# A change to a kernel

A Trainium2 kernel in Tile for eight cores. Each change is traced through the code before it is run; then its result is given, and at the end why.

## The inputs

From the reference program:

~~~python
kernel_name = 'mk_sandwich_d1_jaxref_r8_e15035'
~~~

The reference program's inputs, by name, type and shape, before any split over the cores:

~~~text
L0_attn_x: bfloat16 [4, 1024, 128]
L0_attn_wq: bfloat16 [1024, 128]
L0_attn_wk: bfloat16 [1024, 128]
L0_attn_wv: bfloat16 [1024, 128]
L0_attn_wo: bfloat16 [128, 1024]
L0_ffn_lin0_w: bfloat16 [128, 128]
L0_ffn_lin0_b: bfloat16 [128]
L0_ffn_swi1_w1: bfloat16 [128, 128]
L0_ffn_swi1_b1: bfloat16 [128]
L0_ffn_swi1_w2: bfloat16 [128, 128]
L0_ffn_swi1_b2: bfloat16 [128]
L0_ffn_gate_w: bfloat16 [8, 128]
L0_ffn_exp_w1: bfloat16 [8, 128, 128]
L0_ffn_exp_w3: bfloat16 [8, 128, 128]
L0_ffn_exp_w2: bfloat16 [8, 128, 128]
L0_ffn_sh_w1: bfloat16 [128, 256]
L0_ffn_sh_w3: bfloat16 [128, 256]
L0_ffn_sh_w2: bfloat16 [256, 128]
L0_ffn_lin1_w: bfloat16 [128, 128]
L0_ffn_lin1_b: bfloat16 [128]
L0_ffn_swi2_w1: bfloat16 [128, 128]
L0_ffn_swi2_b1: bfloat16 [128]
L0_ffn_swi2_w2: bfloat16 [128, 128]
L0_ffn_swi2_b2: bfloat16 [128]
~~~

## The kernel

This version passes the check below. Parts that the changes do not touch are left out, as marked.

~~~python
import numpy as np
import ml_dtypes
import concourse.bass as bass
from concourse import mybir
BF = mybir.dt.bfloat16
F32 = mybir.dt.float32
ALU = mybir.AluOpType
ACTF = mybir.ActivationFunctionType
GROUP = [list(range(8))]
PSUM = bass.MemoryType.PSUM
EPS = 1e-5
def input_shard_spec():
# ... lines 13 to 19 left out
def _tables():
    T, hd = 1024, 64
    inv = (1.0 / 10000.0 ** (np.arange(0, hd, 2, dtype=np.float32) / hd)).astype(np.float32)
    fr = np.outer(np.arange(T, dtype=np.float32), inv)
    cos = np.cos(fr).T.astype(np.float32)
    sin = np.sin(fr).T.astype(np.float32)
    cos = np.tile(cos, (4, 1)).astype(ml_dtypes.bfloat16)
    sin = np.tile(sin, (4, 1)).astype(ml_dtypes.bfloat16)
    ident = np.eye(128, dtype=np.float32)
    perm = np.zeros((128, 128), np.float32)
    for p in range(128):
# ... lines 31 to 37 stand in the diff
    "add": [1, 1] + [0] * 14,
    "vp": [0] * 8,
    "ot": [0] * 12,
# ... lines 41 to 46 stand in the diff
        self.pool, self.shape, self.dt, self.name = pool, shape, dt, name
        self.tag, self.bufs, self.real, self.avail = tag, bufs, real, avail
        self.writer = None
        self.readers = []
        self.pending = 0
        self.slotted = False
    def __getitem__(self, idx):
        if self.real is None:
# ... lines 55 to 59 left out
            self.real = self.pool.tile(list(self.shape), self.dt, name=self.name, **kw)
        return self.real[idx]
class Plan:
    GAP = {"PE": 190.0, "DVE": 150.0, "ACT": 200.0, "POOL": 120.0, "CC": 100.0}
# ... lines 64 to 74 stand in the diff
            if t.writer is not None:
                o["deps"].add(t.writer)
            o["deps"].update(t.readers)
        o["deps"].discard(o["n"])
        for t in o["r"]:
            t.readers.append(o["n"])
        for t in o["w"]:
            t.writer, t.readers = o["n"], []
        for t in set(o["r"] + o["w"]):
            t.pending += 1
        self.ops.append(o)
        return o["n"]
    def schedule(self):
        ops = self.ops
# ... lines 89 to 109 left out
        order = []
        mode = 0
        while len(order) < len(ops):
            best = None
            for e in engines:
                cand = []
                for o in ready[e]:
                    t = max(t_ready[o["n"]], free[e]) + (108.0 if e == "PE" and o["mode"] != mode else 0.0)
                    ok = True
                    for x in o["w"]:
                        if x.tag and not x.slotted and x.real is None:
                            heap = slots.setdefault(x.tag, [0.0] * x.bufs)
                            if not heap:
                                ok = False
                                break
                            t = max(t, min(heap))
# ... lines 126 to 132 stand in the diff
                        best = (key, o)
            assert best is not None, "no instruction can start"
            (t, _), o = best
            e = o["eng"]
            ready[e].remove(o)
            for x in o["w"]:
                if x.tag and not x.slotted and x.real is None:
                    x.slotted = True
                    slots[x.tag].remove(min(slots[x.tag]))
            o["start"], o["end"] = t, t + o["dur"]
            if e == "PE":
                mode = o["mode"]
            free[e] = o["end"]
            for x in set(o["r"] + o["w"]):
                x.pending -= 1
                x.last = max(getattr(x, "last", 0.0), o["end"] + self.GAP[e])
                if not x.pending and x.slotted:
                    slots[x.tag].append(x.last)
            order.append(o)
            for u in users[o["n"]]:
# ... lines 153 to 159 stand in the diff
    return 68 + 1.042 * n
def dv2(n):
    return 68 + 0.521 * n
def ac(n):
    return 52 + 0.833 * n
def kernel(tc, ins, outs):
# ... lines 166 to 172 left out
    consts_d = nc.inline_tensor(consts_np, "const_tab")
    plan = Plan()
    plan.rank = K["rank"][3]
    op = plan.op
    sb = tc.tile_pool(name="sb", bufs=1)
    wk_pool = tc.tile_pool(name="wk", bufs=2)
    ps = tc.tile_pool(name="ps", bufs=2, space=PSUM)
    with sb as sb, wk_pool as wk, ps as ps:
        def S_tile():
            return LTile(ps, [128, 2, 512], F32, "S", tag="S", bufs=2)
        def O_tile(shape=(128, 512), dt=F32):
            return LTile(ps, list(shape), dt, "O", tag="O", bufs=4)
        def SB(shape, dt, name):
            return LTile(sb, shape, dt, name)
        def WK(shape, dt, name, bufs, tag=None):
            return LTile(wk, shape, dt, name, tag=tag or name, bufs=bufs)
        def loaded(shape, dt, name, avail):
            t = sb.tile(list(shape), dt, name=name)
            return LTile(sb, shape, dt, name, real=t, avail=avail)
        x_h = [loaded([128, 4, 128], BF, f"x_h{h}", 2200 + 3300 * h) for h in range(2)]
        wraw = {nm: loaded([128, 4, 128], BF, nm + "_raw", av)
                for nm, av in (("wk", 2600), ("wq", 3900), ("wv", 5000))}
        def xload(h):
            nc.sync.dma_start(out=x_h[h][:],
                              in_=xin[0, 512 * h:512 * h + 512, :].rearrange("(p n) d -> p n d", n=4))
# ... lines 198 to 203 stand in the diff
        sinH = [loaded([128, 512], BF, f"sin{h}", 4400 + 2000 * h) for h in range(2)]
        xload(0)
        wload("wk", nc.scalar)
        nc.sync.dma_start(out=con1[:], in_=consts_d[:, 0:256])
        wload("wq", nc.sync)
        nc.sync.dma_start(out=sinH[0][:], in_=sin_d[:, 0:512])
        nc.sync.dma_start(out=cosH[0][:], in_=cos_d[:, 0:512])
        wload("wv", nc.sync)
# ... lines 212 to 217 stand in the diff
        nc.sync.dma_start(out=wo_raw[:], in_=ins["L0_attn_wo"][:, :])
        fw = {}
        for nm in ("lin0_w", "swi1_w1", "swi1_w2", "lin1_w", "swi2_w1", "swi2_w2"):
            w = sb.tile([128, 128], BF, name=nm)
            nc.sync.dma_start(out=w[:], in_=ins["L0_ffn_" + nm][:, :])
            fw[nm] = w
        for nm in ("exp_w1", "exp_w3", "exp_w2"):
            w = sb.tile([128, 8, 128], BF, name=nm)
            nc.sync.dma_start(out=w[:], in_=ins["L0_ffn_" + nm][:, :, :].rearrange("e d h -> d e h"))
            fw[nm] = w
        for nm in ("sh_w1", "sh_w3"):
            w = sb.tile([128, 256], BF, name=nm)
            nc.sync.dma_start(out=w[:], in_=ins["L0_ffn_" + nm][:, :])
            fw[nm] = w
# ... lines 232 to 237 left out
        for i, nm in enumerate(("lin0_b", "swi1_b1", "swi1_b2", "lin1_b")):
            nc.sync.dma_start(out=bias_bf[i:i + 1, :], in_=ins["L0_ffn_" + nm][:].rearrange("(o d) -> o d", o=1))
        biasB = sb.tile([128, 2, 128], BF, name="biasB")
        for i, nm in enumerate(("swi2_b1", "swi2_b2")):
            nc.sync.dma_start(out=biasB[:, i, :], in_=ins["L0_ffn_" + nm][:].partition_broadcast(128))
        inv128 = sb.tile([128, 128], BF, name="inv128")
        neghalf = sb.tile([128, 8], F32, name="neghalf")
        nc.gpsimd.memset(neghalf[:], -0.5)
        Vr = sb.tile([128, 8, 8, 65], BF, name="V")
        nc.gpsimd.memset(Vr[:, :, :, 64:65], 1.0)
        Vt = [LTile(None, None, None, None, real=Vr) for n in range(8)]
# ... lines 249 to 254 left out
        def transpose(o, i):
            nc.tensor.transpose(o, i, ident)
        xn = [[SB([128, 128], BF, f"xn{h}_{n}") for n in range(4)] for h in range(2)]
        xnT = [SB([128, 512], BF, f"xnT{h}") for h in range(2)]
        def ln_half(h):
            st = [SB([128, 6], F32, f"st{h}_{n}") for n in range(4)]
            mv = [SB([128, 2, 2], F32, f"mv{h}{g}") for g in range(2)]
            std = [SB([128, 2], F32, f"std{h}{g}") for g in range(2)]
            rstd = [SB([128, 2], F32, f"rstd{h}{g}") for g in range(2)]
            for g in range(2):
                for n in (2 * g, 2 * g + 1):
                    op("DVE", 202, [x_h[h]], [st[n]], lambda n=n: nc.vector.bn_stats(st[n][:], x_h[h][:, n, :]))
                def aggr(g=g):
                    for n in range(2):
                        nc.vector.bn_aggr(mv[g][:, n, :], st[2 * g + n][:])
                op("DVE", 150, st[2 * g:2 * g + 2], [mv[g]], aggr)
                op("POOL", 178, [mv[g]], [std[g]], lambda g=g: nc.gpsimd.tensor_scalar(
                    std[g][:], mv[g][:, :, 1], EPS, None, ALU.add))
# ... lines 273 to 281 stand in the diff
            op("DVE", 598, [tp], [xnT[h]], lambda: nc.vector.tensor_copy(
                xnT[h][:].rearrange("c (p n) -> c n p", n=4), tp[:]))
        wT = {}
        def wprep(nm):
            for kind in (("R", "T") if nm != "wv" else ("T",)):
                t = SB([128, 512], BF, nm + kind)
                tp = O_tile([128, 4, 128], F32 if kind == "R" else BF)
                def mm(tp=tp, kind=kind):
                    for j in range(4):
                        if kind == "R":
                            nc.tensor.matmul(tp[:, j, :], wraw[nm][:, j, :], perm, start=True, stop=True)
                        else:
                            transpose(tp[:, j, :], wraw[nm][:, j, :])
                op("PE", 320, [wraw[nm], con1], [tp], mm)
                op("ACT", 478, [tp], [t], lambda t=t, tp=tp: nc.scalar.copy(
                    t[:].rearrange("c (p n) -> c n p", n=4), tp[:]))
# ... lines 298 to 304 stand in the diff
            t1 = WK([128, 512], BF, "t1", 3)
            t2 = WK([128, 512], BF, "t2", 3)
            cs, sn, xt = cosH[h], sinH[h], xnT[h]
            wr, wt = wT[nm + "R"], wT[nm + "T"]
            op("PE", 263, [wr, xt], [b], lambda: nc.tensor.matmul(
                b[:], wr[:, 128 * p:128 * p + 128], xt[:], start=True, stop=True))
            op("PE", 263, [wt, xt], [a], lambda: nc.tensor.matmul(
                a[:], wt[:, 128 * p:128 * p + 128], xt[:], start=True, stop=True))
            if act_b:
# ... lines 314 to 320 stand in the diff
            if add_eng == "DVE":
                op("DVE", 335, [t1, t2], [d], lambda: nc.vector.tensor_tensor(d[:], t1[:], t2[:], ALU.add))
            else:
                op("POOL", 1105, [t1, t2], [d], lambda: nc.gpsimd.tensor_tensor(d[:], t1[:], t2[:], ALU.add))
        def vproj(n):
            a = O_tile()
            xt = xnT[n // 4]
            o = 128 * (n % 4)
            op("PE", 263, [xt, wT["wvT"]], [a], lambda: nc.tensor.matmul(
                a[:], xt[:, o:o + 128], wT["wvT"][:], start=True, stop=True))
            if K["vp"][n]:
                op("DVE", 602, [a], [Vt[n]], lambda: nc.vector.tensor_copy(
                    Vr[:, n, :, 0:64], a[:].rearrange("p (h d) -> p h d", h=8)))
            else:
                op("ACT", 478, [a], [Vt[n]], lambda: nc.scalar.copy(
                    Vr[:, n, :, 0:64], a[:].rearrange("p (h d) -> p h d", h=8)))
        CH = [(0, 512), (512, 256), (768, 256)]
        rl_all = sb.tile([128, 64], F32, name="rl_all")
        woT = SB([128, 4, 128], BF, "woT")
        Pt = {}
        def score_groups(q0, w):
            blocks = [(kb, q0, w) for kb in range(q0 // 128)]
            blocks += [(q0 // 128 + j, q0 + 128 * j, w - 128 * j) for j in range(w // 128)]
            groups = []
            for kb, qs, n in blocks:
                for g in groups:
                    used = g[-1][0] + g[-1][3]
                    if used + n <= 512:
                        g.append((used, kb, qs, n))
                        break
                else:
                    groups.append([(0, kb, qs, n)])
            return groups
        def scores(c, p):
            cq0, cw = CH[c]
            for gi, g in enumerate(score_groups(cq0, cw)):
                s = S_tile()
                pt = WK([128, 2, 512], BF, "P", 3, tag=f"P{gi}")
# ... lines 359 to 365 stand in the diff
                        for h in range(2):
                            nc.tensor.matmul(
# ... lines 368 to 379 stand in the diff
                    Pt[c, p, kb] = (pt, o, qs)
        OT = {}
        rl_at = [0]
        def pv(c, p):
            cq0, cw = CH[c]
            nq = cw // 128
# ... lines 386 to 407 stand in the diff
                op("DVE", 90, [o], [rl], lambda o=o, rv=rv: nc.vector.reciprocal(rv, o[:, :, :, 64]))
                op("DVE", 335, [o, rl], [osb], lambda o=o, rv=rv, i0=i0: nc.vector.tensor_tensor(
                    osb[:, i0:i0 + 2, :, :], o[:, :, :, 0:64],
                    rv.unsqueeze(3).broadcast_to([128, 2, 2, 64]), ALU.mult))
            tp = O_tile([128, 512], BF)
# ... lines 413 to 415 left out
            op("PE", 70 * nq, [osb], [tp], tr)
            ot = WK([128, 512], BF, "ot", 2, tag=f"ot{p}")
            if K["ot"][4 * c + p]:
                op("ACT", ac(cw), [tp], [ot], lambda: nc.scalar.copy(ot[:, 0:cw], tp[:, 0:cw]))
            else:
                op("DVE", dv2(cw), [tp], [ot], lambda: nc.vector.tensor_copy(ot[:, 0:cw], tp[:, 0:cw]))
            OT[c, p] = ot
        arecv = {}
        def wo_exchange(c):
            cq0, cw = CH[c]
            nt = cw // 8
            a = O_tile()
            ots = [OT[c, p] for p in range(4)]
            for p in range(4):
                op("PE", 0.52 * cw, [ots[p], woT], [a], lambda p=p: nc.tensor.matmul(
                    a[:, 0:cw], woT[:, p, :], ots[p][:, 0:cw], start=(p == 0), stop=(p == 3)))
            s = SB([128, 8, nt], BF, f"asend{c}")
            r = SB([128, 8, nt], BF, f"arecv{c}")
            op("DVE", dv(cw), [a], [s], lambda: nc.vector.tensor_copy(
                s[:], a[:, 0:cw].rearrange("p (t s) -> p s t", s=8)))
            def send():
                s[:], r[:]
                with tc.collective(replica_groups=GROUP, shared_outs=[r[:]], sems=1) as cc:
                    (recv,) = cc.sems
# ... lines 440 to 446 stand in the diff
            xr = SB([128, 8, 128], BF, "xr")
            def send():
                with tc.collective(replica_groups=GROUP, shared_outs=[xr[:]], sems=1) as cc:
                    (recv,) = cc.sems
                    inc = cc.remote_dma_broadcast_einops(
                        xr[:], x_2[:], remote_sem=recv, rearrange="R p S f -> S p R f")
                    cc.wait_inc(recv, inc, acquire=[xr[:]])
                xrv = xr[:].rearrange("p (j par two) d -> p j par two d", par=2, two=2)
                for par in range(2):
                    nc.sync.dma_start(out=xres[0][64 * par:64 * par + 64, :, :], in_=xrv[0:64, :, par, 0, :])
# ... lines 457 to 463 stand in the diff
        def ffn_prep():
            tp = O_tile([128, 512], BF)
            def tr():
                for pp in range(4):
                    transpose(tp[:, 128 * pp:128 * pp + 128], wo_raw[:, 128 * pp:128 * pp + 128])
            op("PE", 280, [wo_raw, con1], [tp], tr)
            op("DVE", 331, [tp], [woT], lambda: nc.vector.tensor_copy(woT[:].rearrange("p a b -> p (a b)"), tp[:]))
            tpb = O_tile([128, 512], BF)
            def tr2():
                nc.tensor.transpose(tpb[:, 0:8], gate_raw[:], ident[0:8, 0:8])
                nc.tensor.transpose(tpb[:, 8:12], bias_bf[:], ident[0:4, 0:4])
# ... lines 475 to 481 stand in the diff
            cq0, cw_ = CH[c]
            nj = cw_ // 256
            NT = 128 * nj
            nt = cw_ // 8
            nb = 4 // nj
            EPT = 512 // NT
# ... lines 488 to 513 stand in the diff
                    op("DVE", dv(W), [u, s], [dst], lambda: nc.vector.scalar_tensor_tensor(
                        dst[:], s[:], 0.5, u[:, 0:W], ALU.mult, ALU.mult))
            def stats(src, nm):
                s6 = F([128, nj, 6], F32, "s6" + nm)
                m2 = F([128, nj, 2], F32, "m2" + nm)
                rs = F([128, nj], F32, "rs" + nm)
                v = F([128, nj], F32, "v" + nm)
                def st():
                    for j in range(nj):
                        nc.vector.bn_stats(s6[:, j, :], src[:, 128 * j:128 * j + 128])
                def ag():
                    for j in range(nj):
                        nc.vector.bn_aggr(m2[:, j, :], s6[:, j, :])
                op("DVE", 202 * nj, [src], [s6], st)
                op("DVE", 75 * nj, [s6], [m2], ag)
                op("POOL", 175, [m2], [v], lambda: nc.gpsimd.tensor_scalar(v[:], m2[:, :, 1], EPS, None, ALU.add))
                op("POOL", 340 + 165 * nj, [v], [rs], lambda: nc.gpsimd.tensor_tensor(
                    rs[:], v[:], neghalf[:, 0:nj], ALU.pow))
                return m2, rs
# ... lines 533 to 540 left out
            op("PE", 70 * 2 * nb * nj, [r], [ap], gather, mode=2 + nj)
            m2, rs = stats(ap, "a")
            x1 = F([128, NT], F32, "x1")
            def resid():
                for j in range(nj):
                    sl = slice(128 * j, 128 * j + 128)
# ... lines 547 to 553 stand in the diff
                    sl = slice(128 * j, 128 * j + 128)
                    nc.vector.tensor_scalar(
                        xb[:, sl], x1[:, sl], m2b[:, j, 0:1], rsb[:, j:j + 1], ALU.subtract, ALU.mult)
            op("DVE", 140 * nj, [x1, m2b, rsb], [xb], norm)
            tp = O_tile([128, 512], BF)
            def tr():
                for j in range(nj):
                    transpose(tp[:, 128 * j:128 * j + 128], xb[:, 128 * j:128 * j + 128])
# ... lines 562 to 579 stand in the diff
                    nc.tensor.matmul(gl[:, j, :], h1[:, 128 * j:128 * j + 128], gateT[:], start=True, stop=True)
            op("PE", 60 * nj, [h1, gateT], [gl], gmm)
            cw = F([128, nj, 8], BF, "cw")
            top = F([128, nj, 8], F32, "top")
            hd = F([128, nj], F32, "hd")
# ... lines 585 to 588 left out
            op("DVE", 70, [top], [hd], lambda: nc.vector.tensor_scalar_mul(hd[:], top[:, :, 0], -0.5))
            th = F([128, nj, 8], F32, "th")
# ... lines 591 to 595 left out
            op("DVE", 73, [th], [den], lambda: nc.vector.tensor_scalar(den[:], th[:], -1.0, 1.0, ALU.mult, ALU.add))
# ... lines 597 to 599 left out
            op("DVE", 77, [th, rden], [ex], lambda: nc.vector.scalar_tensor_tensor(
                ex[:], th[:], 1.0, rden[:], ALU.add, ALU.mult))
            em = F([128, nj, 8], F32, "em")
            sm = F([128, nj], F32, "sm")
            def emask():
                for j in range(nj):
                    nc.vector.scalar_tensor_tensor(
                        em[:, j, :], gl[:, j, :], top[:, j, 3:4], ex[:, j, :], ALU.is_ge, ALU.mult,
                        accum_out=sm[:, j:j + 1])
# ... lines 609 to 611 left out
            op("DVE", 77, [em, rsm], [cw], lambda: nc.vector.tensor_tensor(
                cw[:], em[:], rsm[:].unsqueeze(2).broadcast_to([128, nj, 8]), ALU.mult))
            mms = []
            hus = []
            for it in range(8 // EPT + 1):
                shared = it == 0
                ne = min(EPT, 2) if shared else EPT
                W = ne * NT
                if hot:
                    S = S_tile()
                    g = u = S
                else:
                    g, u = O_tile(), O_tile()
                def gum(which, t, it=it, shared=shared, ne=ne):
                    wn = ("sh_w1", "sh_w3") if shared else ("exp_w1", "exp_w3")
                    for ee in range(ne):
                        e = EPT * (it - 1) + ee
                        w = fw[wn[which]][:, 128 * ee:128 * ee + 128] if shared else fw[wn[which]][:, e, :]
                        o = t[:, which, NT * ee:NT * ee + NT] if hot else t[:, NT * ee:NT * ee + NT]
                        nc.tensor.matmul(o, w, h1[:], start=True, stop=True)
                op("PE", ne * (10 + 0.52 * NT), [h1], [g], lambda g=g, f=gum: f(0, g))
                op("PE", ne * (10 + 0.52 * NT), [h1], [u], lambda u=u, f=gum: f(1, u))
                hu = F([128, W], BF, f"hu{it}")
                if hot:
                    s = F([128, W], BF, f"s{it}")
# ... lines 637 to 643 stand in the diff
            yT = O_tile([128, NT])
            nm = 8 + 2
            at = [0]
            def acc(w2, src, lo):
                first, last = at[0] == 0, at[0] == nm - 1
                at[0] += 1
                op("PE", 0.52 * NT + 5, [src], [yT], lambda: nc.tensor.matmul(
                    yT[:], w2, src[:, lo:lo + NT], start=first, stop=last))
            for ee in range(2):
                acc(fw["sh_w2"][:, ee, :], hus[0], NT * ee)
            for it in range(1, 8 // EPT + 1):
                cb = O_tile([128, EPT, NT])
                def cbm(cb=cb, it=it):
                    for ee in range(EPT):
                        e = EPT * (it - 1) + ee
                        for j in range(nj):
                            nc.tensor.matmul(
# ... lines 661 to 689 stand in the diff
            ob = F([128, NT], BF, "ob")
            yf = F([128, NT], F32, "yf")
            def fnorm():
                for j in range(nj):
                    sl = slice(128 * j, 128 * j + 128)
                    nc.vector.tensor_scalar(yf[:, sl], f[:, sl], m2c[:, j, 0:1], rsc[:, j:j + 1], ALU.subtract, ALU.mult)
            op("DVE", 140 * nj, [f, m2c, rsc], [yf], fnorm)
            op("DVE", 68 + 1.042 * NT, [yf, x1], [ob], lambda: nc.vector.tensor_tensor(ob[:], yf[:], x1[:], ALU.add))
            def finish():
                ogs = [sb.tile([128, 8, 128], BF, name=f"og{c}_{j}") for j in range(nj)]
                with tc.collective(replica_groups=GROUP, shared_outs=[o[:] for o in ogs], sems=1) as cc:
                    (recv,) = cc.sems
                    inc = 0
                    for j in range(nj):
                        inc += cc.remote_dma_broadcast_einops(
                            ogs[j][:], ob[:, 128 * j:128 * j + 128], remote_sem=recv, repeat="R p f -> S p R f")
                    cc.wait_inc(recv, inc, acquire=[o[:] for o in ogs])
                for j in range(nj):
                    for b in range(nb):
                        eng = nc.scalar if tail and b % 2 else nc.sync
                        eng.dma_start(
# ... lines 711 to 744 stand in the diff
                if pp == 3:
                    wo_exchange(pc)
                    if not K["silu"][pc]:
                        plan.rank = K["rank"][pc]
                        ffn(pc)
                        plan.rank = K["rank"][3]
        last = Pt[2, 3, 7][0]
        op("ACT", 1283 + 94, [last], [warm[1]], lambda: nc.scalar.activation(warm[1][:], last[:, 0, 0:1], ACTF.Silu))
        pv(*order[-1])
        wo_exchange(2)
        for c in range(3):
            if K["silu"][c]:
                plan.rank = K["rank"][c]
# ... lines 758 to 762 left out
~~~

## The check

Each version is built for the chip and then run in the instruction-level simulator with its race detector on. The run must end, and the outputs must be finite and agree with the reference within bounds. A version can fail by a data race, a semaphore race, a deadlock, NaN or inf, wrong values, a read of memory that it has not written, or a refusal by the build. The simulator fills memory that was never written with NaN and refuses most reads of bytes that still belong to an earlier tile. Tile gives a tile its slot at its first write; tiles of one tag take their slots in the order in which the code first writes them, while other ready work may be reordered; a deadlock over slots is found when the kernel is built.

## Change 1, to the kernel above

~~~diff
--- before.py
+++ after.py
@@ -31,7 +31,14 @@
         if p % 16 < 8:
             perm[p + 8, p] = -1.0
             perm[p, p + 8] = 1.0
-    consts = np.concatenate([ident, perm], axis=1).astype(ml_dtypes.bfloat16)
+    r = np.arange(64)[:, None]
+    m = np.arange(128)[None, :]
+    parts = []
+    for lo in (0, 64):
+        sel = (m == r + lo).astype(np.float32)
+        val = np.where(m < r + lo, -3.0e38, 0.0).astype(np.float32)
+        parts += [np.tile(sel, (2, 1)), np.tile(val, (2, 1))]
+    consts = np.concatenate([ident, perm] + parts, axis=1).astype(ml_dtypes.bfloat16)
     return cos, sin, consts
 K = {
     "ab": [1, 1] * 4 + [0, 0] * 4,
@@ -41,6 +48,13 @@
     "silu": [0, 1, 1],
     "rank": [3.0, 2.0, 0.0, 1.0],
     "tol": 100.0,
+    "mask": [0] * 12,
+    "look": [1] * 8,
+    "vpos": [0, 0, 0, 0, 3, 3, 3, 3],
+    "shift": {},
+    "hc": [0] * 6,
+    "t2": [0] * 16,
+    "lnp": [0],
 }
 class LTile:
     def __init__(self, pool, shape, dt, name, tag=None, bufs=None, real=None, avail=0.0):
@@ -64,11 +78,15 @@
     SELF = {"PE": 0.0, "DVE": 125.0, "ACT": 130.0, "POOL": 100.0, "CC": 0.0}
     def __init__(self):
         self.ops = []
+        self.kinds = set()
         self.rank = 0.0
-    def op(self, eng, dur, r, w, fn, lag=0.0, mode=0):
-        o = dict(eng=eng, dur=dur, mode=mode, fn=fn, r=list(r), w=list(w), deps=set(), n=len(self.ops),
-                 prio=(self.rank, len(self.ops)), lag=lag)
+    def op(self, eng, dur, r, w, fn, lag=0.0, mode=0, ahead=0.0, rank=None):
+        kind = eng + "." + fn.__qualname__.split("<locals>.", 1)[-1].replace("<locals>.", "")
+        self.kinds.add(kind)
+        o = dict(eng=eng, dur=dur, mode=mode, ahead=ahead, fn=fn, r=list(r), w=list(w), deps=set(), n=len(self.ops),
+                 prio=(self.rank if rank is None else rank, len(self.ops) + K["shift"].get(kind, 0)), lag=lag)
         for t in o["r"]:
+            assert t.writer is not None or t.real is not None, t.name
             if t.writer is not None:
                 o["deps"].add(t.writer)
         for t in o["w"]:
@@ -126,7 +144,7 @@
                     if ok:
                         cand.append((t, o["prio"], o))
                 for t, prio, o in cand:
-                    if any(p2[0] < prio[0] and t2 < t + o["dur"] - K["tol"] for t2, p2, _ in cand):
+                    if any(p2[0] == 0.0 < prio[0] and t2 < t + o["dur"] - K["tol"] for t2, p2, _ in cand):
                         continue
                     key = (t, prio)
                     if best is None or key < best[0]:
@@ -153,7 +171,7 @@
                 left[u] -= 1
                 if not left[u]:
                     arm(ops[u])
-        order.sort(key=lambda o: (o["start"], o["prio"]))
+        order.sort(key=lambda o: (o["start"] - o["ahead"], o["prio"]))
         self.makespan = max(o["end"] + o["lag"] for o in ops)
         return order
 def dv(n):
@@ -198,6 +216,7 @@
         def wload(nm, eng):
             eng.dma_start(out=wraw[nm][:], in_=ins["L0_attn_" + nm][:, :].rearrange("(p n) c -> p n c", n=4))
         con1 = loaded([128, 256], BF, "con1", 2900)
+        con2 = loaded([128, 512], BF, "con2", 7000)
         ident = con1[:, 0:128]
         perm = con1[:, 128:256]
         cosH = [loaded([128, 512], BF, f"cos{h}", 4800 + 2000 * h) for h in range(2)]
@@ -212,6 +231,7 @@
         xload(1)
         nc.sync.dma_start(out=cosH[1][:], in_=cos_d[:, 512:1024])
         nc.sync.dma_start(out=sinH[1][:], in_=sin_d[:, 512:1024])
+        nc.sync.dma_start(out=con2[:], in_=consts_d[:, 256:768])
         x_2 = loaded([128, 8, 128], BF, "x_2", 9000)
         nc.sync.dma_start(out=x_2[:], in_=xin[0, :, :].rearrange("(p n) d -> p n d", n=8))
         wo_raw = loaded([128, 512], BF, "wo_raw", 9000)
@@ -273,9 +293,12 @@
                 op("POOL", 664, [std[g]], [rstd[g]], lambda g=g: nc.gpsimd.tensor_tensor(
                     rstd[g][:], std[g][:], neghalf[:, 0:2], ALU.pow))
             for n in range(4):
-                op("DVE", 223, [x_h[h], mv[n // 2], rstd[n // 2]], [xn[h][n]], lambda n=n: nc.vector.tensor_scalar(
-                    xn[h][n][:], x_h[h][:, n, :], mv[n // 2][:, n % 2, 0:1], rstd[n // 2][:, n % 2:n % 2 + 1],
-                    ALU.subtract, ALU.mult))
+                on_pool = h == 1 and K["lnp"][0] and n % 2
+                eng = nc.gpsimd if on_pool else nc.vector
+                op("POOL" if on_pool else "DVE", 492 if on_pool else 223, [x_h[h], mv[n // 2], rstd[n // 2]], [xn[h][n]],
+                   lambda n=n, eng=eng: eng.tensor_scalar(
+                       xn[h][n][:], x_h[h][:, n, :], mv[n // 2][:, n % 2, 0:1], rstd[n // 2][:, n % 2:n % 2 + 1],
+                       ALU.subtract, ALU.mult))
             tp = O_tile([128, 4, 128], BF)
             for j in range(4):
                 op("PE", 70, [xn[h][j], con1], [tp], lambda j=j: transpose(tp[:, j, :], xn[h][j][:]))
@@ -298,7 +321,7 @@
                 wT[nm + kind] = t
         kT = [[SB([128, 512], BF, f"kT{p}_{h}") for h in range(2)] for p in range(4)]
         qT = [[SB([128, 512], BF, f"qT{p}_{h}") for h in range(2)] for p in range(4)]
-        def rope(dst, nm, p, h, add_eng, act_b):
+        def rope(dst, nm, p, h, add_eng, act_b, t2_pool):
             a = O_tile()
             b = O_tile()
             d = dst[p][h]
@@ -314,7 +337,10 @@
                 tb = WK([128, 512], BF, "tb", 3)
                 op("ACT", 478, [b], [tb], lambda: nc.scalar.copy(tb[:], b[:]))
                 op("DVE", 602, [a, cs], [t1], lambda: nc.vector.tensor_tensor(t1[:], a[:], cs[:], ALU.mult))
-                op("DVE", 335, [tb, sn], [t2], lambda: nc.vector.tensor_tensor(t2[:], tb[:], sn[:], ALU.mult))
+                if t2_pool:
+                    op("POOL", 1105, [tb, sn], [t2], lambda: nc.gpsimd.tensor_tensor(t2[:], tb[:], sn[:], ALU.mult))
+                else:
+                    op("DVE", 335, [tb, sn], [t2], lambda: nc.vector.tensor_tensor(t2[:], tb[:], sn[:], ALU.mult))
             else:
                 op("DVE", 602, [b, sn], [t2], lambda: nc.vector.tensor_tensor(t2[:], b[:], sn[:], ALU.mult))
                 op("DVE", 602, [a, cs], [t1], lambda: nc.vector.tensor_tensor(t1[:], a[:], cs[:], ALU.mult))
@@ -359,7 +385,8 @@
                 width = max(o + n for (o, _, _, n) in g)
                 q = qT[p][cq0 // 512]
                 ks = {kT[p][kb // 4] for (_, kb, _, _) in g}
-                cost = sum(20 + 0.513 * n for (_, kb, _, n) in g)
+                on_pe = K["mask"][4 * c + p]
+                cost = sum(20 + 0.513 * n + (100 if on_pe and kb * 128 >= cq0 else 0) for (_, kb, _, n) in g)
                 def mm(s=s, g=g, q=q):
                     for (o, kb, qs, n) in g:
                         kk = kT[p][kb // 4]
@@ -368,12 +395,21 @@
                                 s[:, h, o:o + n],
                                 kk[64 * h:64 * h + 64, 128 * (kb % 4):128 * (kb % 4) + 128],
                                 q[64 * h:64 * h + 64, qs % 512:qs % 512 + n],
-                                start=True, stop=True)
-                op("PE", cost, [q] + list(ks), [s], mm, mode=1)
+                                start=True, stop=not (on_pe and kb * 128 >= cq0))
+                        if on_pe and kb * 128 >= cq0:
+                            for j, wd in ((0, 64), (1, 128)):
+                                for h in range(2):
+                                    rows = slice(64 * h, 64 * h + 64)
+                                    nc.tensor.matmul(
+                                        s[:, h, o:o + wd],
+                                        con2[rows, 256 * j:128 + 256 * j],
+                                        con2[rows, 128 + 256 * j:128 + 256 * j + wd],
+                                        start=False, stop=(j == 1))
+                op("PE", cost, [q] + ([con2] if on_pe else []) + list(ks), [s], mm, mode=1)
                 op("ACT", ac(2 * width), [s], [pt], lambda s=s, pt=pt, width=width: nc.scalar.activation(
                     pt[:, :, 0:width], s[:, :, 0:width], ACTF.Exp, scale=0.125))
                 for (o, kb, qs, n) in g:
-                    if kb * 128 >= cq0:
+                    if kb * 128 >= cq0 and not on_pe:
                         op("POOL", 351, [pt], [pt], lambda pt=pt, o=o: nc.gpsimd.affine_select(
                             pt[:, :, o:o + 128], pt[:, :, o:o + 128], [[0, 2], [1, 128]], ALU.is_ge, 0.0,
                             base=0, channel_multiplier=-1))
@@ -386,22 +422,32 @@
             osb = WK([128, 4, 2, 64], BF, "osb", 3)
             for i0 in range(0, nq, 2):
                 o = O_tile([128, 2, 2, 65])
-                need, cnt = [], 0
+                tiles = []
                 for i in range(i0, i0 + 2):
-                    nk = cq0 // 128 + i + 1
-                    cnt += nk
-                    need += [Pt[c, p, kb][0] for kb in range(nk)] + [Vt[kb] for kb in range(nk)]
-                def mm(o=o, i0=i0):
+                    for kb in range(cq0 // 128 + i + 1):
+                        if Pt[c, p, kb][0] not in tiles:
+                            tiles.append(Pt[c, p, kb][0])
+                parts = [tiles[:-1], tiles[-1:]] if p == 3 and len(tiles) > 1 else [tiles]
+                done = set()
+                for part in parts:
+                    blocks = []
                     for h in range(2):
                         for i in range(i0, i0 + 2):
                             nk = cq0 // 128 + i + 1
-                            for kb in range(nk):
-                                pt, off, qs = Pt[c, p, kb]
-                                col = off + cq0 + 128 * i - qs
-                                nc.tensor.matmul(
-                                    o[:, i - i0, h, :], pt[:, h, col:col + 128], Vr[:, kb, 2 * p + h, :],
-                                    start=(kb == 0), stop=(kb == nk - 1))
-                op("PE", 34 * 2 * cnt, list(set(need)), [o], mm)
+                            mine = [kb for kb in range(nk) if Pt[c, p, kb][0] in part]
+                            for kb in mine:
+                                blocks.append((h, i, kb, not done, False))
+                                done.add((h, i))
+                    if part[-1] is tiles[-1]:
+                        blocks[-1] = blocks[-1][:4] + (True,)
+                    def mm(o=o, i0=i0, blocks=blocks):
+                        for h, i, kb, first, last in blocks:
+                            pt, off, qs = Pt[c, p, kb]
+                            col = off + cq0 + 128 * i - qs
+                            nc.tensor.matmul(
+                                o[:, i - i0, h, :], pt[:, h, col:col + 128], Vr[:, kb, 2 * p + h, :],
+                                start=first, stop=last)
+                    op("PE", 34 * len(blocks), list(part) + [Vt[kb] for kb in sorted({b[2] for b in blocks})], [o], mm)
                 rl = SB([128, 1], F32, "rl_dep")
                 rv = rl_all[:, rl_at[0]:rl_at[0] + 4].rearrange("p (i h) -> p i h", i=2)
                 rl_at[0] += 4
@@ -440,7 +486,7 @@
                     inc = cc.remote_dma_broadcast_einops(
                         r[:], s[:], remote_sem=recv, rearrange="R p S f -> S p R f")
                     cc.wait_inc(recv, inc, acquire=[r[:]])
-            op("CC", 100, [s], [r], send, lag=2400 + 2.5 * cw)
+            op("POOL", 500, [s], [r], send, lag=1900 + 2.5 * cw)
             arecv[c] = r
         xres = [SB([128, 2, 128], BF, "xresA"), SB([128, 1, 128], BF, "xresB"), SB([128, 1, 128], BF, "xresC")]
         def x_exchange():
@@ -457,7 +503,19 @@
                 for ci, p0 in ((1, 64), (2, 96)):
                     for b in range(4):
                         nc.sync.dma_start(out=xres[ci][32 * b:32 * b + 32, 0, :], in_=xr[p0:p0 + 32, 2 * b, :])
-            op("CC", 100, [x_2], xres, send, lag=12000)
+            op("POOL", 1200, [x_2], xres, send, lag=12000)
+        xstat = {}
+        def x_stats(c):
+            s6 = SB([128, 6], F32, f"xs6{c}")
+            m2 = SB([128, 1, 2], F32, f"xm2{c}")
+            vxe = SB([128, 1], F32, f"vxe{c}")
+            op("DVE", 202, [xres[c]], [s6], lambda: nc.vector.bn_stats(s6[:], xres[c][:, 0, :]))
+            op("DVE", 75, [s6], [m2], lambda: nc.vector.bn_aggr(m2[:, 0, :], s6[:]))
+            op("DVE", 70, [m2], [vxe], lambda: nc.vector.tensor_scalar_add(vxe[:], m2[:, 0, 1:2], EPS))
+            xstat[c] = (m2, vxe)
+        fold = {nm: SB([128, 128], BF, nm + "F") for nm in ("swi1_w1", "swi1_w2", "swi2_w1", "swi2_w2")}
+        biasF = SB([128, 2], F32, "biasF")
+        biasC = SB([128, 4], BF, "biasC")
         gateT = SB([128, 8], BF, "gateT")
         biasT = SB([128, 4], F32, "biasT")
         bhalf = SB([128, 1], F32, "bhalf")
@@ -475,7 +533,30 @@
             op("PE", 100, [gate_raw, bias_bf, con1], [tpb], tr2)
             op("DVE", 70, [tpb], [gateT], lambda: nc.vector.tensor_copy(gateT[:], tpb[:, 0:8]))
             op("DVE", 70, [tpb], [biasT], lambda: nc.vector.tensor_copy(biasT[:], tpb[:, 8:12]))
-            op("DVE", 70, [biasT], [bhalf], lambda: nc.vector.tensor_scalar_mul(bhalf[:], biasT[:, 1:2], 0.5))
+            op("DVE", 70, [tpb], [biasC], lambda: nc.vector.tensor_copy(biasC[:], tpb[:, 8:12]))
+            tl = O_tile([128, 2, 128], BF)
+            def tr3():
+                transpose(tl[:, 0, :], fw["lin0_w"][:])
+                transpose(tl[:, 1, :], fw["lin1_w"][:])
+            op("PE", 140, [con1, wo_raw], [tl], tr3)
+            linT = SB([128, 2, 128], BF, "linT")
+            op("ACT", 265, [tl], [linT], lambda: nc.scalar.copy(linT[:], tl[:]))
+            tf = O_tile([128, 512])
+            def prod():
+                for i, nm in enumerate(fold):
+                    nc.tensor.matmul(tf[:, 128 * i:128 * i + 128], linT[:, i // 2, :], fw[nm][:], start=True, stop=True)
+            op("PE", 270, [linT], [tf], prod)
+            for i, nm in enumerate(fold):
+                op("ACT", 159, [tf], [fold[nm]], lambda i=i, nm=nm: nc.scalar.copy(
+                    fold[nm][:], tf[:, 128 * i:128 * i + 128]))
+            tb2 = O_tile([128, 2])
+            def bprod():
+                for i, nm in enumerate(("swi1_w1", "swi1_w2")):
+                    nc.tensor.matmul(tb2[:, i:i + 1], fw[nm][:], biasC[:, 0:1], start=True, stop=True)
+            op("PE", 70, [biasC], [tb2], bprod)
+            op("DVE", 70, [tb2, biasT], [biasF], lambda: nc.vector.tensor_tensor(
+                biasF[:], tb2[:], biasT[:, 1:3], ALU.add))
+            op("DVE", 70, [biasF], [bhalf], lambda: nc.vector.tensor_scalar_mul(bhalf[:], biasF[:, 0:1], 0.5))
         def ffn(c):
             tail = c == 2
             hot = K["silu"][c]
@@ -488,26 +569,26 @@
             r = arecv[c]
             def F(shape, dt, name):
                 return SB(shape, dt, f"{name}_{c}")
-            def silu_mul(dst, W, nm, g, u, bg=None, bu=None):
+            def silu_mul(dst, W, nm, g, u, biased=False, rank=None):
                 s = F([128, W], BF, "s" + nm)
-                gd = [g] + ([biasT, bhalf] if bg else [])
+                gd = [g] + ([biasF, bhalf] if biased else [])
                 if hot:
                     op("ACT", ac(W), gd + [warm[1]], [s], lambda: nc.scalar.activation(
-                        s[:], g[:, 0:W], ACTF.Silu, **(dict(bias=bg[0]) if bg else {})))
+                        s[:], g[:, 0:W], ACTF.Silu, **(dict(bias=biasF[:, 0:1]) if biased else {})))
                 else:
                     t = F([128, W], BF, "t" + nm)
                     op("ACT", ac(W), gd, [t], lambda: nc.scalar.activation(
-                        t[:], g[:, 0:W], ACTF.Tanh, scale=0.5, **(dict(bias=bg[1]) if bg else {})))
+                        t[:], g[:, 0:W], ACTF.Tanh, scale=0.5, **(dict(bias=bhalf[:, 0:1]) if biased else {})))
                     gb = g
-                    if bg:
+                    if biased:
                         gb = F([128, W], F32, "gb" + nm)
                         op("DVE", dv(W), gd, [gb], lambda: nc.vector.tensor_scalar(
-                            gb[:], g[:, 0:W], bg[0], 0.5, ALU.add, ALU.mult))
+                            gb[:], g[:, 0:W], biasF[:, 0:1], 0.5, ALU.add, ALU.mult))
                     op("DVE", dv(W), [t, gb], [s], lambda: nc.vector.scalar_tensor_tensor(
                         s[:], t[:], 1.0, gb[:, 0:W], ALU.add, ALU.mult))
-                if bu is not None:
-                    op("DVE", dv(W), [u, s, biasT], [dst], lambda: nc.vector.scalar_tensor_tensor(
-                        dst[:], u[:, 0:W], bu, s[:], ALU.add, ALU.mult))
+                if biased:
+                    op("DVE", dv(W), [u, s, biasF], [dst], lambda: nc.vector.scalar_tensor_tensor(
+                        dst[:], u[:, 0:W], biasF[:, 1:2], s[:], ALU.add, ALU.mult))
                 elif hot:
                     op("DVE", dv(W), [u, s], [dst], lambda: nc.vector.tensor_tensor(dst[:], s[:], u[:, 0:W], ALU.mult))
                 else:
@@ -547,7 +628,23 @@
                     nc.vector.scalar_tensor_tensor(
                         x1[:, sl], ap[:, sl], rs[:, j:j + 1], xres[c][:, j, :], ALU.mult, ALU.add)
             op("DVE", 202 * nj, [ap, rs, xres[c]], [x1], resid)
-            m2b, rsb = stats(x1, "b")
+            if nj > 1:
+                m2b, rsb = stats(x1, "b")
+            else:
+                m2b, vxe = xstat[c]
+                cov = F([128, 1], F32, "cov")
+                junk = F([128, NT], F32, "junk")
+                w1 = F([128, 1], F32, "w1")
+                w2_ = F([128, 1], F32, "w2_")
+                rsb = F([128, 1], F32, "rsb")
+                op("DVE", 202, [ap, xres[c]], [cov, junk], lambda: nc.vector.scalar_tensor_tensor(
+                    junk[:], ap[:], 2.0 / 128.0, xres[c][:, 0, :], ALU.mult, ALU.mult, accum_out=cov[:]))
+                op("POOL", 175, [m2, rs, cov], [w1], lambda: nc.gpsimd.tensor_scalar(
+                    w1[:], m2[:, 0, 1:2], rs[:, 0:1], cov[:, 0:1], ALU.mult, ALU.add))
+                op("POOL", 175, [w1, rs, vxe], [w2_], lambda: nc.gpsimd.tensor_scalar(
+                    w2_[:], w1[:], rs[:, 0:1], vxe[:, 0:1], ALU.mult, ALU.add))
+                op("POOL", 505, [w2_], [rsb], lambda: nc.gpsimd.tensor_tensor(
+                    rsb[:], w2_[:], neghalf[:, 0:1], ALU.pow))
             xb = F([128, NT], BF, "xb")
             def norm():
                 for j in range(nj):
@@ -562,18 +659,13 @@
             op("PE", 70 * nj, [xb], [tp], tr)
             hT = F([128, NT], BF, "hT")
             op("DVE", dv2(NT), [tp], [hT], lambda: nc.vector.tensor_copy(hT[:], tp[:, 0:NT]))
-            a = O_tile()
-            op("PE", 0.52 * NT, [hT], [a], lambda: nc.tensor.matmul(
-                a[:, 0:NT], fw["lin0_w"][:], hT[:], start=True, stop=True))
-            h0 = F([128, NT], BF, "h0")
-            op("DVE", dv(NT), [a, biasT], [h0], lambda: nc.vector.tensor_scalar_add(h0[:], a[:, 0:NT], biasT[:, 0:1]))
             g1, u1 = O_tile(), O_tile()
-            op("PE", 0.52 * NT, [h0], [g1], lambda: nc.tensor.matmul(
-                g1[:, 0:NT], fw["swi1_w1"][:], h0[:], start=True, stop=True))
-            op("PE", 0.52 * NT, [h0], [u1], lambda: nc.tensor.matmul(
-                u1[:, 0:NT], fw["swi1_w2"][:], h0[:], start=True, stop=True))
+            op("PE", 0.52 * NT, [hT, fold["swi1_w1"]], [g1], lambda: nc.tensor.matmul(
+                g1[:, 0:NT], fold["swi1_w1"][:], hT[:], start=True, stop=True))
+            op("PE", 0.52 * NT, [hT, fold["swi1_w2"]], [u1], lambda: nc.tensor.matmul(
+                u1[:, 0:NT], fold["swi1_w2"][:], hT[:], start=True, stop=True))
             h1 = F([128, NT], BF, "h1")
-            silu_mul(h1, NT, "a", g1, u1, bg=(biasT[:, 1:2], bhalf[:, 0:1]), bu=biasT[:, 2:3])
+            silu_mul(h1, NT, "a", g1, u1, biased=True)
             gl = O_tile([128, nj, 8])
             def gmm():
                 for j in range(nj):
@@ -637,7 +729,7 @@
                     op("ACT", ac(W), [S, warm[1]], [s], lambda s=s, S=S, W=W: nc.scalar.activation(
                         s[:], S[:, 0, 0:W], ACTF.Silu))
                     op("DVE", dv(W), [S, s], [hu], lambda s=s, S=S, W=W, hu=hu: nc.vector.tensor_tensor(
-                        hu[:], s[:], S[:, 1, 0:W], ALU.mult))
+                        hu[:], s[:], S[:, 1, 0:W], ALU.mult), rank=plan.rank + (0.25 if tail else 0.0))
                 else:
                     silu_mul(hu, W, f"e{it}", g, u)
                 hus.append(hu)
@@ -661,29 +753,31 @@
                                 cb[:, ee, 128 * j:128 * j + 128], cw[:, j, e:e + 1].broadcast_to([128, 128]), ident,
                                 start=True, stop=True)
                 op("PE", 290, [cw], [cb], cbm)
-                cbs = F([128, 512], BF, f"cbs{it}")
-                op("ACT", 478, [cb], [cbs], lambda cb=cb, cbs=cbs: nc.scalar.copy(
-                    cbs[:], cb[:].rearrange("p a b -> p (a b)")))
                 hc = F([128, 512], BF, f"hc{it}")
-                op("DVE", 335, [hus[it], cbs], [hc], lambda it=it, cbs=cbs, hc=hc: nc.vector.tensor_tensor(
-                    hc[:], hus[it][:], cbs[:], ALU.mult))
+                if K["hc"][(0, 4, 6)[c] + it - 1 if c < 2 else 0] and c < 2 or c == 2 and it == 1:
+                    op("DVE", 602, [hus[it], cb], [hc], lambda it=it, cb=cb, hc=hc: nc.vector.tensor_tensor(
+                        hc[:], hus[it][:], cb[:].rearrange("p a b -> p (a b)"), ALU.mult))
+                else:
+                    cbs = F([128, 512], BF, f"cbs{it}")
+                    op("ACT", 478, [cb], [cbs], lambda cb=cb, cbs=cbs: nc.scalar.copy(
+                        cbs[:], cb[:].rearrange("p a b -> p (a b)")))
+                    op("DVE", 335, [hus[it], cbs], [hc], lambda it=it, cbs=cbs, hc=hc: nc.vector.tensor_tensor(
+                        hc[:], hus[it][:], cbs[:], ALU.mult))
                 for ee in range(EPT):
                     acc(fw["exp_w2"][:, EPT * (it - 1) + ee, :], hc, NT * ee)
             h2 = F([128, NT], BF, "h2")
             op("DVE", dv(NT), [yT], [h2], lambda: nc.vector.tensor_copy(h2[:], yT[:]))
-            a2 = O_tile()
-            op("PE", 0.52 * NT, [h2], [a2], lambda: nc.tensor.matmul(
-                a2[:, 0:NT], fw["lin1_w"][:], h2[:], start=True, stop=True))
-            h3 = F([128, NT], BF, "h3")
-            op("DVE", dv(NT), [a2, biasT], [h3], lambda: nc.vector.tensor_scalar_add(h3[:], a2[:, 0:NT], biasT[:, 3:4]))
             g2, u2 = O_tile(), O_tile()
             for t, k in ((g2, 0), (u2, 1)):
                 def bmm(t=t, k=k):
                     for j in range(nj):
                         sl = slice(128 * j, 128 * j + 128)
                         nc.tensor.matmul(t[:, sl], inv128[:], biasB[:, k, :], start=True, stop=False)
-                        nc.tensor.matmul(t[:, sl], h3[:, sl], fw[("swi2_w1", "swi2_w2")[k]][:], start=False, stop=True)
-                op("PE", 140 * nj, [h3], [t], bmm)
+                        nm = ("swi2_w1", "swi2_w2")[k]
+                        nc.tensor.matmul(
+                            t[:, sl], biasC[:, 3:4].broadcast_to([128, 128]), fw[nm][:], start=False, stop=False)
+                        nc.tensor.matmul(t[:, sl], h2[:, sl], fold[nm][:], start=False, stop=True)
+                op("PE", 210 * nj, [h2, biasC, fold["swi2_w1"], fold["swi2_w2"]], [t], bmm)
             f = F([128, NT], F32, "f")
             silu_mul(f, NT, "f", g2, u2)
             m2c, rsc = stats(f, "c")
@@ -711,34 +805,44 @@
                             out=out[nb * j + b, cq0:cq0 + cw_, :].rearrange("(t s) d -> t (s d)", s=8),
                             in_=ogs[j][nt * b:nt * b + nt, :, :].rearrange("p s d -> p (s d)"))
             done = SB([128, 1], F32, "done")
-            op("CC", 100, [ob], [done], finish, lag=3000 + 3000)
+            op("POOL", 500, [ob], [done], finish, lag=5500 + 700 * nj)
         ET = mybir.EngineType
         op("ACT", 1283 + 94, [], [warm[0]], lambda: nc.scalar.activation(warm[0][:], epst[:], ACTF.Exp))
         order = [(c, p) for c in range(3) for p in range(4)]
         def ropes(k):
             c2, p2 = order[k]
             for i, (dst, nm) in enumerate(((kT, "wk"), (qT, "wq"))):
-                rope(dst, nm, p2, c2, ("POOL", "DVE")[K["add"][2 * k + i]], K["ab"][2 * k + i])
+                rope(dst, nm, p2, c2, ("POOL", "DVE")[K["add"][2 * k + i]], K["ab"][2 * k + i], K["t2"][2 * k + i])
+        plan.rank = 0.0
         ln_half(0)
         wprep("wk")
         wprep("wq")
         ropes(0)
+        recorded = {0}
+        def ropes_upto(k):
+            for i in range(k + 1):
+                if i < 8 and i not in recorded:
+                    recorded.add(i)
+                    ropes(i)
         for k, (c, p) in enumerate(order):
             scores(c, p)
+            plan.rank = K["rank"][3]
             if k == 0:
                 wprep("wv")
-                ropes(1)
-                for n in range(4):
-                    vproj(n)
-                x_exchange()
             if k == 1:
                 ln_half(1)
-            if 2 <= k + 1 < 8:
-                ropes(k + 1)
+            if k < 8:
+                ropes_upto(k + max(1, K["look"][k]) if k > 1 else max(k + 1, min(3, k + K["look"][k])))
+            for n in range(8):
+                if K["vpos"][n] == k:
+                    vproj(n)
+            if k == 0:
+                x_exchange()
             if k == 3:
-                for n in range(4, 8):
-                    vproj(n)
                 ffn_prep()
+            if k == 5:
+                x_stats(1)
+                x_stats(2)
             if k >= 1:
                 pc, pp = order[k - 1]
                 pv(pc, pp)
~~~

### Trace

1. The diff, in order.
 - `consts`: widened by four blocks. `K` gains keys, mostly zero.
 - `Plan.op`: gains `ahead`, `rank`, a kind name and a written-before-read assert. The `tol` rule and sort key change.
 - `con2`: a new tile and a DMA.
 - `ln_half`: optional Pool normalisation. `rope`: optional Pool product.
 - `scores`: optional mask on TensorE.
 - `pv`: one `start` per O bank, and two parts for p == 3.
 - Collectives: planned on POOL instead of CC.
 - `x_stats`: statistics of `xres[1]` and `xres[2]`.
 - `ffn_prep`: folded weights `fold`, plus `biasF` and `biasC`.
 - `ffn`: `silu_mul` on `biasF`, an algebraic variance for nj == 1, no lin0/lin1 stage, a direct `hc`, and a third matmul in `bmm`.
 - Driver: `ropes_upto`, `vpos`, ranks.

2. Constants. `r` is (64,1) and `m` is (1,128), so `sel` and `val` are (64,128). Tiling makes them (128,128), and two passes give 512 columns. With 256 before them the total is 768, and `consts_d[:, 256:768]` fits `con2` [128,512]. The value -3.0e38 is finite in bf16. `"mask": [0] * 12` makes `on_pe` 0, so `stop=not (0 ...)` is True and the affine_select remains. `con2` is loaded and never multiplied. `lnp` and `t2` are zero, so those Pool branches are off.

3. Does the new assert fire? It is tested while ops are recorded.
 - k=0 gives `max(1, min(3, 1))` = 1, so `ropes(1)`; k=1 gives 2; k=2 gives 3.
 - k=3 gives 4, so `ropes(4)` reads `xnT[1]`, written by `ln_half(1)` at k=1.
 - k=4 to 6 record 5 to 7, and k=7 adds nothing. `scores(1,0)` at k=4 finds `kT[0][1]`.
 - V blocks 0-3 are recorded at k=0 after `wprep("wv")`, and 4-7 at k=3. `pv(1,0)` at k=5 needs kb up to 5.
 - `woT` and `fold` come at k=3, before `wo_exchange(0)` and `ffn(0)` at k=4.
 - `x_stats` at k=5 follows `x_exchange` at k=0. `ffn(1)` and `ffn(2)` come after the loop, once `warm[1]` is written.

 Every printed read is preceded by its write.

4. Can the planner choose nothing? A candidate is skipped only if a rank 0.0 candidate exists in the same list, and rank 0.0 ones are never skipped (`0.0 < prio[0]` fails). `ahead` is zero at every printed call, so sorting by start keeps producers before readers and a freed slot before its taker.

5. Does splitting `pv` hold O slots in a cycle? For p == 3, c == 0 there are two O tiles out of four held across two parts. The missing P tile comes from scores, which use S and P tags. A P slot frees after earlier pv ops, which can use the two other O slots. `yT` may hold a third, leaving one to circulate. No cycle shows in the printed lines; the exact schedule cannot be computed here because lines 89 to 109 are left out.

6. Do the accumulation flags of `pv` give right sums? Take c=0, p=3, i0=0. `score_groups(0,512)` gives groups [kb0], [kb1,kb3], [kb2], so tiles are [P0,P1] and parts are [P0],[P1]. Part one emits (h0,i0,kb0) with start True, then (h0,i1), (h1,i0), (h1,i1) with start False. Part two emits kb1 for i1 at each h, the last with stop True. The O tile holds 260 fp32, 1040 bytes, in one 2 KiB bank. The Trainium skill's PSUM page says `first_mm` clears the bits of the whole bank in the written quadrants, and a later matmul overwrites where the bit is clear and adds where it is set. The four column ranges are disjoint, so each first visit overwrites and each later one adds. For i0=2 the parts are [P0,P1],[P2], with kb3 in P1, and every (h,i) is likewise first seen in part one. Other tiles use other banks, so no foreign start falls in between. The sums are complete.

7. Are the folded products oriented correctly? `linT` holds lin0 and lin1 transposed. `matmul(tf, linT[:, i // 2, :], fw[nm])` gives lin @ w, with i 0,1 on lin0 and 2,3 on lin1, matching `fold`'s order. Then `g1 = fold.T @ hT` equals the former two stages. `tb2` is w.T @ lin0_b, plus `biasT[:, 1:3]`, which holds the swi1 biases. `bhalf` follows `biasF`. Four `start=True` matmuls in `tf` use disjoint columns and none accumulates later, so cleared bits do no harm. The transposes write bf16 from bf16.

8. `bmm`: the broadcast `biasC[:, 3:4]` stationary gives lin1_b @ w on every token, added to the bias product and to `h2.T @ fold`. Flags run True/False, False/False, False/True per slice; slice 0 finishes before slice 1 starts. The closure's `nm` is local to `bmm`.

9. Does dropping mean(ap) from `m2b` shift values? For nj == 1 the mean is that of `xres` only. `resid` forms `ap*rs + xres` with no mean subtracted, although `stats` measures variance about a mean. The gather lines 533 to 540 are left out, but a passing layer norm of this form implies centred `ap`. Then variance is rs²·var(ap) + 2·rs·cov + var(x). `cov` sums 2/128·ap·xres; `w1 = var*rs + cov`; `w2_ = w1*rs + vxe`, with EPS in `vxe`. That agrees. `accum_out` with mult is the sum used in `emask`. Pool operands here are all SBUF fp32; `ap` is read by VectorE as its only PSUM input.

10. `hc`: index reaches 3 for c=0 and 5 for c=1, in range. For c=2, it=1, VectorE reads `hus[1]` and `cb` from PSUM, both 512 wide, one PSUM input.

11. Collectives planned on POOL keep the same body and symmetric order on all cores. `wait_inc` still acquires what later reads use. SBUF growth is a few KiB, partly offset by removed `h0`, `h3` and one `cbs`; the full total cannot be formed.

12. The riskiest access is the start=False visit in `pv`, closed by the single start that clears the bank. The remaining doubts are the centring behind `m2b` and the unseen schedule. Nothing found fails on a printed line, so the forecast is that it passes.

Verdict before the run: it passes the check (chance of passing: 80 in 100).

### Result

The version passed the check.

## Why change 1 passed

A near version read memory that it had not written, or went out of bounds:

~~~text
concourse.bass_interp.WorkerFailure: Worker process crashed during simulation: 1 (exit code 1), 2 (exit code 1), 3 (exit code 1), 4 (exit code 1), 5 (exit code 1), 6 (exit code 1), 7 (exit code 1)
Worker 1 raised RuntimeError: Attempt to read data for sbuf tensor asend1_1098 (id: 212) accessed memory that's uninitialized
(The other workers' errors are in this exception's `raised`, and on stderr.)
~~~

From that version to this one:

~~~diff
--- before.py
+++ after.py
@@ -487,5 +487,5 @@
                         r[:], s[:], remote_sem=recv, rearrange="R p S f -> S p R f")
                     cc.wait_inc(recv, inc, acquire=[r[:]])
-            op("POOL", 500, [s], [r], send, lag=1900 + 2.5 * cw, ahead=900)
+            op("POOL", 500, [s], [r], send, lag=1900 + 2.5 * cw)
             arecv[c] = r
         xres = [SB([128, 2, 128], BF, "xresA"), SB([128, 1, 128], BF, "xresB"), SB([128, 1, 128], BF, "xresC")]
@@ -806,5 +806,5 @@
                             in_=ogs[j][nt * b:nt * b + nt, :, :].rearrange("p s d -> p (s d)"))
             done = SB([128, 1], F32, "done")
-            op("POOL", 500, [ob], [done], finish, lag=5500 + 700 * nj, ahead=900)
+            op("POOL", 500, [ob], [done], finish, lag=5500 + 700 * nj)
         ET = mybir.EngineType
         op("ACT", 1283 + 94, [], [warm[0]], lambda: nc.scalar.activation(warm[0][:], epst[:], ACTF.Exp))
~~~

The easiest break was the emission order of the sends, now planned on POOL. The new sort is `order.sort(key=lambda o: (o["start"] - o["ahead"], o["prio"]))`. With `ahead=0.0` the key is the planned start, so the copy `op("DVE", dv(cw), [a], [s], ...)` that fills `asend` stands before the broadcast that reads `s[:]`.

The near version gave the sends `ahead=900`. For chunks 1 and 2 (`cw` 256) that copy lasts only 68 + 1.042 × 256 ≈ 335. If the send starts within 565 of the copy's planned end, its key falls below the copy's key, and it stands first in the sorted order. Tile derives dependencies from the instructions as traced, so a broadcast emitted ahead of its producer has no write to wait for. The message names `asend1_1098` as uninitialized, which matches chunk 1's send buffer. Dropping `ahead=900` from both ops, `send` and `finish`, is the only difference between the versions, and this one passes. Only chunk 1's send reads that buffer and only chunk 1's copy writes it, so the message fixes the pair; the emitted order itself is not printed.

The deciding rule, producers emitted before consumers, comes from the code's sort and Tile's access-history tracking; the failure comes from the message.

The trace in hindsight. The forecast was right. Step 4 decided it: "`ahead` is zero at every printed call, so sorting by start keeps producers before readers". It closed the risk that the near version shows, though step 12 named the `pv` flags as riskiest.

One clause of step 5 is false, on the safe side: for c == 0 `yT` cannot hold a third O tile beside the two of `pv(0, 3)`, because `ffn(0)` depends through `arecv[0]` on that same `pv`. Recounted: `consts` 256 + 4 × 128 = 768 columns; an O tile 2 × 2 × 65 = 260 fp32, 1040 bytes; `hc` index at most 3 for c=0 and 5 for c=1.

Step 5 rested on the left-out lines 89 to 109. Step 9 inferred centred `ap` from left-out lines 533 to 540. The pass settles, for the check, the slot order, the values of the folded weights and the dropped mean, and space; it settles nothing about the chip.

To carry over. When a planner's sort key gains a lead term for an op, check that the op cannot be emitted ahead of the op that writes its input, because Tile orders a read only after writes already traced.
